# A change to a kernel

A Trainium2 kernel in raw Bass. Each change is traced through the code before it is run; then its result is given, and at the end why.

## The kernel

This version passes the check below. Parts that the changes do not touch are left out, as marked.

~~~python
import concourse.bass as bass
from concourse import mybir
from contextlib import ExitStack
F32, F16, BF16, I32 = mybir.dt.float32, mybir.dt.float16, mybir.dt.bfloat16, mybir.dt.int32
ALU = mybir.AluOpType
ACT = mybir.ActivationFunctionType
AX = mybir.AxisListType
P = 128
E1, F1, FS = 8, 352, 1408
LANES = P // E1
TE = F1 // LANES
TS = FS // P
TILES = TE + TS
Q_BITS = 8
B, T, N = 8, 256, 512
NC = N // P
HEADS, DH = 16, 32
HPC = P // DH
# ... lines 19 to 25 left out
def layer0(nc, dram, xs, wk, w_qkv, w_split):
    ctx = ExitStack()
    with ctx:
        sb = lambda n, s, d=F32: ctx.enter_context(nc.sbuf_tensor(n, s, d))
# ... lines 30 to 34 left out
        w_out = sb("w_out", [P, NC, N])
        w_up = sb("w_up", [P, NC, H0])
        w_dn = sb("w_dn", [P, HC, N])
        hid = sb("hid", [P, HC, T])
# ... lines 39 to 51 stand in the diff
        b_up, b_dn, b_scan, g_q, g_k = vecs[:, 44:60], sb("b_dn", [P, NC]), sb("b_scan", [P, NC]), vecs[:, 60:61], vecs[:, 61:62]
        eps = vecs[:, 62:63]
# ... lines 54 to 60 left out
        nmax = sb("nmax", [P, HPC, 2])
        psum_e = sb("psum_e", [P, HEADS, 2])
        rinv = sb("rinv", [P, HEADS, 2])
        late = sb("late", [P, N + H0 + NC * T])
# ... lines 65 to 72 stand in the diff
        names = ("x_in xs_in emb_in qkv_in wo_in lora vec_in coupling_in codes0 codes1 "
                 "eye gch mm_ss amps "
                 "p_nrm p_qk p_hr p_v p_s p_t p_pv p_wo p_up p_dn "
                 "a_sqx a_rstd a_sq a_hr a_v a_exp a_oT a_up "
# ... lines 77 to 88 stand in the diff
        n = ffn_quad[-1][-1] + 1
        assert n == ffn_last[0] and ffn_last[-1] == 2 * HC - 1
        @block.sync
        def _(sp):
            sp.dma_start(vecs[:, 0:62], dram["vecs"]).then_inc(S["vec_in"], 16)
            sp.dma_start(b_dn[:], dram["b_dn"]).then_inc(S["vec_in"], 16)
            sp.dma_start(b_scan[:], dram["b_scan"]).then_inc(S["vec_in"], 16)
            sp.dma_start(w_emb[:], dram["w_emb"]).then_inc(S["emb_in"], 16)
            sp.wait_ge(S["qkv_in"], 16)
            for half, factors in enumerate((lora_up, lora_dn)):
                sp.dma_start(factors, dram["lora"][half]).then_inc(S["lora"], 16)
            for h in range(PIECES):
# ... lines 101 to 103 left out
                if h < PIECES // 2:
                    cols = slice(h % 2 * PIECE, h % 2 * PIECE + PIECE)
                    sp.dma_start(codes[u], dram["up_q"][:, h // 2, cols]).then_inc(codes_in[u], 16)
                    for half in range(2):
                        sp.dma_start(scales[u][half * 64:half * 64 + 64, :],
                                     dram["up_s"][2 * (h // 2) + half, cols].partition_broadcast(64)).then_inc(codes_in[u], 16)
                else:
                    hc = 2 * (h - PIECES // 2)
                    sp.dma_start(codes[u], dram["dn_q"][:, hc:hc + 2, :].rearrange("p a n -> p (a n)")).then_inc(codes_in[u], 16)
                    for a in range(2):
                        for half in range(2):
                            sp.dma_start(scales[u][half * 64:half * 64 + 64, a * N:(a + 1) * N],
                                         dram["dn_s"][2 * (hc + a) + half].partition_broadcast(64)).then_inc(codes_in[u], 16)
                if h == 1:
# ... lines 118 to 148 stand in the diff
            pl.memset(eps, 1e-6).then_inc(S["gch"], 1)
# ... lines 150 to 153 left out
            pl.affine_select(out=hv, in_=hv, compare_op=ALU.is_ge, fill=0.0, base=0,
                             pattern=[[-DH, HPC], [0, DH]], channel_multiplier=1).then_inc(S["gch"], 1)
# ... lines 156 to 205 stand in the diff
            act.wait_ge(S["emb_in"], 16)
            act.dma_start(w_qkv[:], dram["w_qkv"]).then_inc(S["qkv_in"], 16)
# ... lines 208 to 211 left out
            def relu(n, j):
                act.wait_ge(S["p_up"], n * RELUS + j + 1)
# ... lines 214 to 220 stand in the diff
                act.wait_ge(S["achain"], b * 5 + 1)
                act.activation(rs[:, 1, :], rs[:, 0, :], ACT.Exp, scale=-0.5).then_inc(S["a_rstd"], 1)
                def square(c):
                    act.wait_ge(S["p_qk"], b * NC + c + 1)
                    act.activation(sqh[:, c % 2], G[c % 2][:].rearrange("p (a t) -> p a t", a=2), ACT.Square).then_inc(S["a_sq"], 1)
                square(0)
                for c in range(NC):
                    if c + 1 < NC:
                        square(c + 1)
                    act.wait_ge(S["p_hr"], b * NC + c + 1)
                    act.activation(rh[:, c % 2], Rb[c % 2][:].rearrange("p (a t) -> p a t", a=2), ACT.Ln, scale=1.0 / DH, bias=eps).then_inc(S["achain"], 1)
                    act.wait_ge(S["achain"], b * 5 + 2 + c)
                    act.activation(rh[:, c % 2], rh[:, c % 2], ACT.Exp, scale=-0.5).then_inc(S["a_hr"], 1)
                    if ffn and c in (0, 2):
                        relu(b - 1, c // 2)
# ... lines 236 to 241 stand in the diff
                            relu(b - 1, part // 2)
                def exps(h):
                    act.wait_ge(S["d_max"], b * HEADS + h + 1)
                    for qc in range(2):
# ... lines 246 to 251 stand in the diff
                for c in range(NC):
                    exps(HPC * c)
                    exps(HPC * c + 1)
                    if c:
                        gathered(c - 1)
                    relus(ffn_quad[c][0:2])
                    exps(HPC * c + 2)
                    relus(ffn_quad[c][2:3])
                    exps(HPC * c + 3)
                    relus(ffn_quad[c][3:])
# ... lines 262 to 269 stand in the diff
        def _(pe):
            mm = nc.tensor.matmul
# ... lines 272 to 313 left out
            def batch(b, ffn):
# ... lines 315 to 406 left out
        def _(dve):
            count = [0]
            def link(ins, at=None):
                count[0] += 1
                ins.then_inc(S["chain"], 1)
                dve.wait_ge(S["chain"], count[0] if at is None else at + count[0])
# ... lines 413 to 422 left out
            def restore(h):
# ... lines 424 to 426 left out
                dve.scalar_tensor_tensor(scales[u], codes[u], 7.5, scales[u], ALU.subtract, ALU.mult).then_inc(S["scaled"], 1)
                dve.wait_ge(S["mm_lora"], h + 1)
                dve.wait_ge(S["scaled"], h + 1)
                for i in range(2):
                    if h < PIECES // 2:
                        dst = w_up[:, h // 2, h % 2 * PIECE + i * 512:h % 2 * PIECE + (i + 1) * 512]
                    else:
# ... lines 434 to 446 stand in the diff
                dve.wait_ge(S["a_rstd"], b + 1)
                link(dve.tensor_tensor(xn[:], xb, rs[:, 1:2, :].to_broadcast([P, NC, T]), ALU.mult), at)
                for c in range(NC):
                    ins = dve.tensor_scalar(xn[:, c, :], xn[:, c, :], amp[:, c, bass.ds(b, 1)], ss[:, NC + c, bass.ds(b, 1)], ALU.mult, ALU.add)
                ins.then_inc(S["d_xn"], 1)
                for c in range(NC):
# ... lines 453 to 458 stand in the diff
                    dve.tensor_reduce(nmax[:, h % HPC, :], X[h % HPC][:].rearrange("p (a t) -> p a t", a=2), AX.X, ALU.max, negate=True).then_inc(S["d_max"], 1)
                def normed(h):
                    dve.wait_ge(S["a_exp"], b * HEADS + h + 1)
                    dve.reciprocal(rinv[:, h, :], psum_e[:, h, :]).then_inc(S["d_rinv"], 1)
# ... lines 463 to 466 left out
                def turned(h):
                    dve.wait_ge(S["p_t"], b * HEADS + h + 1)
# ... lines 469 to 474 stand in the diff
                    row_max(h + 1)
# ... lines 476 to 487 left out
                for i in range(2):
# ... lines 489 to 491 left out
                    dve.tensor_tensor(x1[:, 2 * i:2 * i + 2, :].rearrange("p a t -> p (a t)"), Rb[i][:], oT[:, 2 * i:2 * i + 2, :].rearrange("p a t -> p (a t)"), ALU.add).then_inc(S["d_x1"], 1)
                if ffn:
# ... lines 494 to 501 stand in the diff
NG = T // G
GT = G * B
W = NC * B
# ... lines 505 to 517 left out
def layer1(nc, dram, xs, wk, cT, w_split, out):
    ctx = ExitStack()
    with ctx:
        sb = lambda n, s, d=F32: ctx.enter_context(nc.sbuf_tensor(n, s, d))
# ... lines 522 to 526 left out
        unshift = sb("unshift", [P, NC])
# ... lines 528 to 538 left out
        trace = sb("trace", [P, NC, G + 1, B])
        tokens = trace[:, :, 1:G + 1, :]
# ... lines 541 to 547 stand in the diff
        rt = sb("rt", [P, 2, E1 + 1]); top = sb("top", [P, 2, 8]); topi = sb("topi", [P, 2, 8], mybir.dt.uint32); topf = sb("topf", [P, 2, 8])
# ... lines 549 to 555 stand in the diff
        pact = ctx.enter_context(nc.psum_tensor("pact", [P, 512], F32))
# ... lines 557 to 559 left out
        pd = [ctx.enter_context(nc.psum_tensor(f"pd{i}", [P, 512], F32)) for i in range(2)]
        pr_ = ctx.enter_context(nc.psum_tensor("prouter", [P, 512], F32))
# ... lines 562 to 568 stand in the diff
        S = {n: sem("l1_" + n) for n in names}
        wsem = [S["wg0"], S["wg1"]]; dsem = [S["wd0"], S["wd1"]]
        block = ctx.enter_context(nc.Block())
        v3 = lambda ap: ap.rearrange("p (c b) -> p c b", b=B)
        xv = xs[:, 0:NC * B * T].rearrange("p (c b t) -> p c b t", c=NC, b=B)
# ... lines 574 to 576 left out
        def walk(eng, step, last_tile):
            with eng.Fori(0, G // 2) as i:
                for u in range(2):
                    step(None, i, u, 2 * i + u, True, False, False)
            def group(seg, scan, old):
                if old:
                    last_tile(seg - 1)
                for i in range(2):
                    for u in range(2):
                        step(seg, i, u, G + seg * G + 2 * i + u, scan, True, old)
                with eng.Fori(2, G // 2) as i:
                    for u in range(2):
                        step(seg, i, u, G + seg * G + 2 * i + u, scan, True, old)
            group(0, True, False)
            with eng.Fori(1, NG - 1) as seg:
                group(seg, True, True)
            group(NG - 1, False, True)
            last_tile(NG - 1)
        def gate_row(i, u):
            return (i * 3) // 32 if u else (i * 3 - 3) // 32
        @block.sync
        def _(sp):
            sp.dma_start(b_scan[:], dram["b_scan"]).then_inc(S["vin"], 16)
            sp.dma_start(wr[:], dram["w_router"]).then_inc(S["vin"], 16)
            sp.dma_start(state[0][:], dram["cond"]).then_inc(S["vin"], 16)
            sp.dma_start(qraw[:], dram["cond"]).then_inc(S["vin"], 16)
            def load_up(tile, slot, done):
# ... lines 604 to 615 stand in the diff
                sp.dma_start(out[:, :, bass.ds(seg * G, G), :], oo[:]).then_inc(S["stored"], 16)
            def group(seg, old):
# ... lines 618 to 640 left out
        def _(pl):
# ... lines 642 to 664 left out
            K = 8
# ... lines 666 to 672 left out
            def step(seg, i, u, t, scan, tile, old):
                if not scan:
                    return
                at = 2 + t * K
# ... lines 677 to 681 left out
                pl.sem_inc(S["plseq"], 1)
# ... lines 683 to 687 left out
                pl.sem_inc(S["plseq"], 1)
# ... lines 689 to 694 left out
                pl.sem_inc(S["plseq"], 1)
# ... lines 696 to 700 left out
                pl.sem_inc(S["plseq"], 1)
# ... lines 702 to 704 left out
                pl.sem_inc(S["plseq"], 1)
# ... lines 706 to 709 left out
                pl.sem_inc(S["plseq"], 1)
# ... lines 711 to 713 left out
        def _(act):
# ... lines 715 to 722 left out
            def step(seg, i, u, t, scan, tile, old):
                for s in range(4):
# ... lines 725 to 733 left out
                    first = tile and isinstance(i, int) and i == 0
                    if s == 0 and (scan or (first and u == 0)):
                        if not scan:
                            act.wait_ge(S["clip_ready"], T + 1)
                        if first and u == 1:
                            act.wait_ge(S["q_low"], 2 * seg + 2)
                        slot = G if first and u == 0 else 2 * i + u
                        act.activation(trace[:, :, bass.ds(slot, 1), :].rearrange("p c o b -> p c (o b)"), v3(state[0][:]), ACT.Identity).then_inc(S["traced"], 1)
                    if tile:
                        at = (i, u, s) if isinstance(i, int) else None
                        if at == (0, 0, 0):
                            act.wait_ge(S["traced"], seg * G + G + 1)
                            act.activation(qg[:].rearrange("p c (t b) -> p c t b", b=B), tokens, ACT.Identity, scale=kp[:, 7:8]).then_inc(S["copied"], 1)
# ... lines 747 to 753 stand in the diff
                                ins = act.activation(ex[:, c, E1:E1 + 1], rt[:, c, E1:E1 + 1], ACT.Exp, scale=-1.0)
                            ins.then_inc(S["rt_exp"], 1)
                        if at == (0, 1, 1):
                            silu(seg * TILES)
# ... lines 758 to 768 stand in the diff
            pe.wait_ge(S["eye"], 2)
# ... lines 770 to 772 left out
            pe.sem_inc(S["up_done"], 2)
            pe.sem_inc(S["dn_done"], 2)
# ... lines 775 to 780 left out
            def gate(slot, n, ks):
                if 0 in ks:
                    pe.wait_ge(wsem[slot], 16 * loads(slot, n))
                    pe.wait_ge(S["ha_ready"], n[0] * TILES + n[1] + 1)
                    pe.wait_ge(S["q_low"], 2 * n[0] + 2)
                ins = split_product(pg, slot, 0, ks)
                if NC - 1 in ks:
                    ins.then_inc(S["gate_done"], 1)
            def up(slot, n, ks):
                if 0 in ks:
                    pe.wait_ge(S["hb_ready"], n[0] * TILES + n[1] + 1)
                ins = split_product(pu, slot, 1, ks)
                if NC - 1 in ks:
                    ins.then_inc(S["up_done"], 1)
            def down(slot, seg, j, dloads, ms_):
                if 0 in ms_:
# ... lines 797 to 804 stand in the diff
                seg, i = n[0], n[2]
                return seg * (17 if slot == 0 else 16) + i + 1
            def down_loads(u, seg, i):
                return 16 * (seg * 17 + i + 1) if u else 16 * (seg * 16 + i)
            def step(seg, i, u, t, scan, tile, old):
                if tile:
                    n = (seg, 2 * i + u, i)
                    def part(j, ms_):
                        g = seg if j < G // 2 else seg - 1
# ... lines 814 to 833 stand in the diff
                        pe.wait_ge(S["th_ready"], t * 4 + s + 1)
# ... lines 835 to 845 left out
            def route(seg, c):
                if c == 0:
                    pe.wait_ge(S["copied"], seg + 1)
                for k in range(NC):
                    ins = mm(pr_[:, 16 * c:16 * c + E1 + 1], qg[:, k, c * P:(c + 1) * P], wr[:, k, :], start=(k == 0), stop=(k == NC - 1))
                if c:
                    ins.then_inc(S["rt_mm"], 1)
            def spread_gates(seg):
                pe.wait_ge(S["rt_wide"], seg + 1)
                for r in range(2):
                    for c in range(2):
                        ins = nc.tensor.transpose(pr_[:, r * GT + c * P:r * GT + (c + 1) * P], wide[:, c, r, :], ident[:])
# ... lines 858 to 864 stand in the diff
                n = (seg, TILES - 1, 16)
                gate(0, n, [0, 1, 2, 3])
                up(0, n, [0, 1, 2, 3])
# ... lines 868 to 872 left out
        def _(dve):
            setup = [0]
            def link(ins, wait=True):
                setup[0] += 1
                ins.then_inc(S["rchain"], 1)
                if wait:
                    dve.wait_ge(S["rchain"], setup[0])
# ... lines 880 to 897 left out
            for row in (cq[:, 4, :], c2[:, 2, :], c3[:, 1, :], c4[:]):
                link(dve.tensor_scalar(row, row, kp[:, 11:12], None, ALU.mult), False)
            dve.wait_ge(S["vin"], 64)
            link(dve.tensor_scalar(unshift[:], b_scan[:], -1.0, ALPHA / BETA, ALU.mult, ALU.add))
# ... lines 902 to 913 stand in the diff
            def step(seg, i, u, t, scan, tile, old):
# ... lines 915 to 920 left out
                at = (i, u) if tile and isinstance(i, int) else None
# ... lines 922 to 924 left out
                for s in range(4):
                    gap, idle, late = [], [], []
                    n = 2 * i + u
                    if at == (0, 0):
# ... lines 929 to 937 stand in the diff
                    elif at == (0, 1):
                        idle.append(router[1 + s])
                        if old:
                            late.append(lambda: sums(seg - 1, s))
                        if s == 1:
                            late.append(lambda: act_gate(seg * TILES, True))
# ... lines 944 to 958 stand in the diff
                        dve.wait_ge(S["t32_ready"], t * 4 + s + 1)
                        dve.tensor_tensor(th[:, :, 1, :], v3(t32), th[:, :, 0, :], ALU.subtract).then_inc(S["tl_ready"], 1)
# ... lines 961 to 975 left out
                        dve.tensor_reduce(nxt[:], pscan[:, 0:3, 0:W].rearrange("p a w -> p w a"), AX.X, ALU.add).then_inc(S["q_ready"], 1)
# ... lines 977 to 981 left out
            def act_gate(n, at_once=False):
                if at_once:
                    dve.wait_ge(S["hb_ready"], n + 1)
                dve.wait_ge(S["sg_ready"], n + 1)
                dve.scalar_tensor_tensor(ha[:], sg[:], 1.0, pg[:, 0:GT], ALU.add, ALU.mult).then_inc(S["ha_ready"], 1)
# ... lines 987 to 1012 stand in the diff
                base_ = setup[0]
# ... lines 1014 to 1018 left out
                def largest():
                    dve.wait_ge(S["rt_mm"], seg + 1)
                    chain(dve.tensor_copy(rt[:], pr_[:, 0:32].rearrange("p (c e) -> p c e", c=2)[:, :, 0:E1 + 1]))
                    dve.sem_inc(S["dveseq"], 1)
# ... lines 1023 to 1038 left out
                def weights():
# ... lines 1040 to 1051 left out
                def spread():
                    dve.wait_ge(S["rt_tr"], seg + 1)
                    chain(dve.tensor_copy(gates[:].rearrange("p a t -> p (a t)"), pr_[:]))
                    dve.sem_inc(S["dveseq"], 1)
                    assert k[0] == RL, k
# ... lines 1057 to 1072 stand in the diff
def arranged(inputs, np):
    g = lambda n: np.asarray(inputs[n])
    rows = lambda a: a.reshape(a.shape[0] // P, P, *a.shape[1:])
    part = lambda a: np.moveaxis(rows(a), 0, 1)
    up_q, dn_q = g("L0_ffn_w_up_q").T, g("L0_ffn_w_down_q").T
    a = {
# ... lines 1079 to 1083 left out
        "vecs": np.concatenate([part(g("cond_2048").T).reshape(P, NC * B), part(g("L0_cond_b_emb")), part(g("L0_cond_g_norm")),
                                part(g("L0_ffn_b_up")), np.tile(g("L0_cond_g_q"), HPC)[:, None], np.tile(g("L0_cond_g_k"), HPC)[:, None]], 1),
# ... lines 1086 to 1091 left out
    down = np.concatenate([g("L1_ffn_Wd").reshape(E1, TE, LANES, N).transpose(1, 0, 2, 3).reshape(TE, P, N), g("L1_ffn_Sd").reshape(TS, P, N)], 0)
    a["w_tiles"] = np.concatenate([columns("L1_ffn_Wg", "L1_ffn_Sg"), columns("L1_ffn_Wu", "L1_ffn_Su"), down], 2)
# ... lines 1094 to 1097 left out
def kernel(**inputs):
# ... lines 1099 to 1103 left out
    arrays, dram = {}, {}
    for name, a in arranged(inputs, _np).items():
        arrays[f"in_{name}"] = a
        dram[name] = nc.dram_tensor(f"in_{name}", a.shape, _mybir.dt.from_np(a.dtype), kind="ExternalInput").ap()
# ... lines 1108 to 1111 left out
~~~

## The check

Each version is built for the chip and then run in the instruction-level simulator with its race detector on. The run must end, and the outputs must be finite and agree with the reference within bounds. A version can fail by a data race, a semaphore race, a deadlock, NaN or inf, wrong values, a read of memory that it has not written, or a refusal by the build. The simulator fills memory that was never written with NaN and refuses most reads of bytes that still belong to an earlier tile. The race detector takes semaphore waits and drains, with what follows from them, as order. Queue order serves between TensorE's matmuls and transposes, except in the row-tile case below; on another engine it does not order a compute instruction's write after an earlier compute instruction's read, whatever the distance. It also counts as data races, when nothing orders them, two engines on one PSUM bank and 32-partition quadrant, reads included; two matmuls from different row tiles of one tiling mode into one bank and quadrant; and two Pool instructions in which different Q7 cores both read or both write the same 16 partitions, the cores being counted from each operand's start partition. A wait on an engine's compute instruction covers its earlier compute instructions. Most reads of SBUF or PSUM bytes last written under another tensor's name are refused, padding included.

## Change 1, to the kernel above

~~~diff
--- before.py
+++ after.py
@@ -39,13 +39,12 @@
         staging = hid[:].rearrange("p a t -> p (a t)")
         codes = [staging[:, u * 2048:u * 2048 + PIECE].bitcast(I32) for u in range(2)]
         scales = [staging[:, u * 2048 + PIECE:u * 2048 + 2 * PIECE] for u in range(2)]
-        work = sb("work", [P, 5 * NC * T])
-        sq = work[:, 0:1024].rearrange("p (c t) -> p c t", c=NC)
-        xn = work[:, 1024:2048].rearrange("p (c t) -> p c t", c=NC)
-        sqh = work[:, 2048:3072].rearrange("p (u a t) -> p u a t", u=2, a=2)
-        rh = work[:, 3072:4096].rearrange("p (u a t) -> p u a t", u=2, a=2)
-        prT = work[:, 2048:4096].rearrange("p (u a t) -> p u a t", u=HPC, a=2)
-        v = work[:, 4096:5120].rearrange("p (a n) -> p a n", a=2)
+        work = sb("work", [P, 4 * NC * T])
+        sq = xn = work[:, 0:1024].rearrange("p (c t) -> p c t", c=NC)
+        sqh = work[:, 1024:2048].rearrange("p (u a t) -> p u a t", u=2, a=2)
+        rh = work[:, 2048:3072].rearrange("p (u a t) -> p u a t", u=2, a=2)
+        prT = work[:, 1024:3072].rearrange("p (u a t) -> p u a t", u=HPC, a=2)
+        v = work[:, 3072:4096].rearrange("p (a n) -> p a n", a=2)
         vecs = sb("vecs", [P, 64])
         condT = vecs[:, 0:NC * B].rearrange("p (c b) -> p c b", b=B)
         b_emb, g_norm = vecs[:, 32:40], vecs[:, 40:44]
@@ -65,8 +64,10 @@
         x1 = late[:, 0:NC * T].rearrange("p (c t) -> p c t", c=NC)
         oT = late[:, N + H0:].rearrange("p (c t) -> p c t", c=NC)
         lora_up, lora_dn = late[0:R, 0:N + H0], late[32:32 + R, 0:N + H0]
-        half_in = [sb(f"half_in{a}", [P, N]) for a in range(2)]
-        half_out = [sb(f"half_out{a}", [P, 2, N], F16) for a in range(2)]
+        part_in = [sb(f"part_in{a}", [P, N]) for a in range(3)]
+        part_out = [sb(f"part_out{a}", [P, 2, N], F16) for a in range(3)]
+        third = part_in[2][:, 0:N // 2].bitcast(F16)
+        largest = late[:, NC * T:NC * T + 3 * TILES]
         bank = [ctx.enter_context(nc.psum_tensor(f"l0bank{i}", [P, 512], F32)) for i in range(8)]
         X, Ob, D = bank[0:4], bank[4:6], bank[6:8]
         G, Rb = X[0:2], X[2:4]
@@ -77,12 +78,16 @@
                  "d_xn d_qk d_max d_rinv d_pn d_pt d_x1 d_x2 "
                  "chain achain seq plseq "
                  "mm_lora scaled stage "
-                 "half_in0 half_in1 half_out0 half_out1 half_read half_split plmul summed gmax").split()
+                 "part_in0 part_in1 part_in2 part_out0 part_out1 part_out2 part_hi part_done part_third widest gmax wscale").split()
         S = {n: sem("l0_" + n) for n in names}
         block = ctx.enter_context(nc.Block())
         xv = xs[:, 0:NC * B * T].rearrange("p (c b t) -> p c b t", c=NC, b=B)
         codes_in = [S["codes0"], S["codes1"]]
-        half_loaded, half_stored = [S["half_in0"], S["half_in1"]], [S["half_out0"], S["half_out1"]]
+        part_loaded, part_stored = [S[f"part_in{a}"] for a in range(3)], [S[f"part_out{a}"] for a in range(3)]
+        SHARE = TILES // 3
+        PARTS = 3 * SHARE
+        def tile_of(b, first, k):
+            return (b - first) * SHARE + k // 3
         RELUS = HC // 2
         ffn_norm, ffn_qk, ffn_last = [0, 1, 2], [3, 4], [29, 30, 31]
         ffn_quad = [list(range(5 + 6 * c, 11 + 6 * c)) for c in range(NC)]
@@ -118,31 +123,46 @@
                     sp.dma_start(xv[:, :, 1:, :], dram["x"][:, :, 1:, :]).then_inc(S["xs_in"], 16)
                 if h == 3:
                     sp.dma_start(w_out[:], dram["w_out"]).then_inc(S["wo_in"], 16)
-            def load_half(tile, a, reads):
-                sp.wait_ge(S["half_read"], reads)
+            def load_part(tile, a, reads):
+                sp.wait_ge(S["part_done"], reads)
                 sp.sem_inc(S["seq"], 1)
-                sp.dma_start(half_in[a][:], dram["w_tiles"][bass.ds(tile, 1), :, a * N:(a + 1) * N].rearrange("o p n -> (o p) n")).then_inc(half_loaded[a], 16)
+                sp.dma_start(part_in[a][:], dram["w_tiles"][bass.ds(tile, 1), :, a * N:(a + 1) * N].rearrange("o p n -> (o p) n")).then_inc(part_loaded[a], 16)
             with sp.Fori(0, TILES) as tile:
-                for a in range(2):
-                    load_half(tile, a, 2 * tile + a + 1)
-            with sp.Fori(0, TILES) as tile:
-                for a in range(2):
-                    load_half(tile, a, 2 * TILES + 2 * tile + a + 1)
-                for a in range(2):
-                    sp.wait_ge(S["half_split"], 2 * tile + a + 1)
+                for a in range(3):
+                    load_part(tile, a, 3 * tile + a + 1)
+            def load_again(tile, a):
+                if a == 2:
+                    sp.wait_ge(part_stored[2], 32 * tile + 32)
                     sp.sem_inc(S["seq"], 1)
-                    sp.dma_start(w_split[bass.ds(tile, 1), :, a * 2 * N:(a + 1) * 2 * N].rearrange("o p n -> (o p) n"),
-                                 half_out[a][:].rearrange("p h n -> p (h n)")).then_inc(half_stored[a], 16)
+                load_part(tile, a, 3 * TILES + 3 * tile + a + 1)
+            def store_part(tile, a):
+                sp.wait_ge(S["part_done"], 3 * TILES + 3 * tile + a + 4)
+                sp.sem_inc(S["seq"], 1)
+                sp.dma_start(w_split[bass.ds(tile, 1), :, a * 2 * N:(a + 1) * 2 * N].rearrange("o p n -> (o p) n"),
+                             part_out[a][:].rearrange("p h n -> p (h n)")).then_inc(part_stored[a], 16)
+                if a == 2:
+                    sp.wait_ge(S["part_third"], tile + 1)
+                    sp.sem_inc(S["seq"], 1)
+                    sp.dma_start(w_split[bass.ds(tile, 1), :, 6 * N:7 * N].rearrange("o p n -> (o p) n"), third).then_inc(part_stored[2], 16)
+            for a in range(3):
+                load_again(0, a)
+            with sp.Fori(0, TILES - 1) as tile:
+                for a in range(3):
+                    store_part(tile, a)
+                    load_again(tile + 1, a)
+            for a in range(3):
+                store_part(TILES - 1, a)
             sp.wait_ge(S["p_v"], 2 * B)
             sp.dma_start(w_qkv[:, :, 0:N], dram["coupling"]).then_inc(S["coupling_in"], 16)
             sp.wait_ge(S["coupling_in"], 16)
             for a in range(2):
-                sp.wait_ge(half_stored[a], 16 * TILES + 16)
+                sp.wait_ge(part_stored[a], 16 * TILES + 16)
+            sp.wait_ge(part_stored[2], 32 * TILES + 32)
         @block.gpsimd
         def _(pl):
-            pl.sem_inc(S["half_read"], 2)
-            for a in range(2):
-                pl.sem_inc(half_stored[a], 16)
+            pl.sem_inc(S["part_done"], 3)
+            for a in range(3):
+                pl.sem_inc(part_stored[a], 32 if a == 2 else 16)
             pl.memset(ones[:], 1.0).then_inc(S["gch"], 1)
             pl.memset(ident[:], 0.0).then_inc(S["gch"], 1)
             pl.memset(headones[:], 1.0).then_inc(S["gch"], 1)
@@ -156,50 +176,24 @@
             pl.wait_ge(S["gch"], 6)
             pl.affine_select(out=hv, in_=hv, compare_op=ALU.is_ge, fill=0.0, base=DH - 1,
                              pattern=[[DH, HPC], [0, DH]], channel_multiplier=-1).then_inc(S["eye"], 1)
-            bound, size = half_out[0][:].rearrange("p h n -> p (h n)").bitcast(F32), half_out[1][:].rearrange("p h n -> p (h n)").bitcast(F32)
-            pl.memset(bound, 0.0).then_inc(S["summed"], 1)
-            with pl.Fori(0, TILES) as tile:
-                for a in range(2):
-                    n = 2 * tile + a
-                    pl.wait_ge(half_loaded[a], 16 * tile + 16)
-                    pl.wait_ge(S["summed"], n + 1)
-                    pl.sem_inc(S["plseq"], 1)
-                    pl.tensor_scalar(size, half_in[a][:], 0.0, 2.0, ALU.max, ALU.mult).then_inc(S["plmul"], 1)
-                    pl.wait_ge(S["plmul"], n + 1)
-                    pl.tensor_tensor(size, size, half_in[a][:], ALU.subtract).then_inc(S["half_read"], 1)
-                    pl.wait_ge(S["half_read"], n + 3)
-                    pl.tensor_tensor(bound, bound, size, ALU.add).then_inc(S["summed"], 1)
-            pl.wait_ge(S["summed"], 2 * TILES + 1)
+            pl.wait_ge(S["widest"], 1)
             steps = [0]
             def link(ins):
                 steps[0] += 1
                 ins.then_inc(S["gmax"], 1)
                 pl.wait_ge(S["gmax"], steps[0])
-            width = N // 2
-            while width >= 1:
-                one, other = bound[:, 0:width], bound[:, width:2 * width]
-                link(pl.tensor_tensor(one, one, other, ALU.subtract))
-                link(pl.tensor_scalar(one, one, 0.0, None, ALU.max))
-                link(pl.tensor_tensor(one, one, other, ALU.add))
-                width //= 2
-            link(pl.tensor_copy(wk[:, 2:3], bound[:, 0:1]))
             link(pl.partition_all_reduce(wk[:, 2:3], wk[:, 2:3], P, bass.bass_isa.ReduceOp.max))
             link(pl.tensor_scalar(wk[:, 2:3], wk[:, 2:3], 2.0 ** -100, None, ALU.max))
             ki = wk[:].bitcast(I32)
             link(pl.tensor_scalar(ki[:, 2:3], ki[:, 2:3], 2.0 ** -23, None, ALU.mult))
             link(pl.tensor_scalar(ki[:, 0:1], ki[:, 2:3], -2.0 ** 23, float((254 + 13) << 23), ALU.mult, ALU.add))
             link(pl.tensor_scalar(ki[:, 1:2], ki[:, 2:3], 2.0 ** 23, float((13 + Q_BITS) << 23), ALU.mult, ALU.subtract))
+            pl.sem_inc(S["wscale"], 1)
             with pl.Fori(0, TILES) as tile:
-                for a in range(2):
-                    pl.wait_ge(half_loaded[a], 16 * (TILES + tile) + 16)
-                    pl.wait_ge(half_stored[a], 16 * tile + 16)
-                    pl.sem_inc(S["plseq"], 1)
-                    pl.tensor_scalar(half_out[a][:, 0, :], half_in[a][:], wk[:, 0:1], None, ALU.mult)
-                    pl.tensor_scalar(half_in[a][:], half_in[a][:], wk[:, 0:1], None, ALU.mult).then_inc(S["plmul"], 1)
-                    pl.wait_ge(S["plmul"], 2 * TILES + 2 * tile + a + 1)
-                    pl.tensor_tensor(half_out[a][:, 1, :], half_in[a][:], half_out[a][:, 0, :], ALU.subtract).then_inc(S["half_split"], 1)
-                    pl.wait_ge(S["half_split"], 2 * tile + a + 1)
-                    pl.sem_inc(S["half_read"], 1)
+                pl.wait_ge(S["part_done"], 3 * TILES + 3 * tile + 6)
+                pl.wait_ge(part_stored[2], 32 * tile + 32)
+                pl.sem_inc(S["plseq"], 1)
+                pl.tensor_scalar(third, part_out[2][:, 0, :], 2.0 ** -11, None, ALU.mult).then_inc(S["part_third"], 1)
         @block.scalar
         def _(act):
             act.dma_start(xv[:, :, 0, :], dram["x"][:, :, 0, :]).then_inc(S["x_in"], 16)
@@ -214,7 +208,12 @@
                 for i in range(2):
                     ins = act.activation(hid[:, 2 * j + i, :], D[j % 2][:, i * T:(i + 1) * T], ACT.Relu, bias=b_up[:, 2 * j + i:2 * j + i + 1])
                 ins.then_inc(S["a_up"], 1)
-            def batch(b, ffn):
+            def high(b, k):
+                tile, a = tile_of(b, 4, k), k % 3
+                act.wait_ge(part_loaded[a], 16 * (TILES + tile) + 16)
+                act.wait_ge(part_stored[a], 32 * tile + 32 if a == 2 else 16 * tile + 16)
+                act.activation(part_out[a][:, 0, :], part_in[a][:], ACT.Identity, scale=wk[:, 0:1]).then_inc(S["part_hi"], 1)
+            def batch(b, ffn, weights=None):
                 act.activation(sq[:], xv[:, :, bass.ds(b, 1), :].rearrange("p c o t -> p c (o t)"), ACT.Square).then_inc(S["a_sqx"], 1)
                 act.wait_ge(S["p_nrm"], b + 1)
                 act.activation(rs[:, 0, :], Ob[0][:, 0:T], ACT.Ln, scale=1.0 / N, bias=eps).then_inc(S["achain"], 1)
@@ -236,6 +235,8 @@
                 for i in range(2):
                     act.wait_ge(S["p_v"], b * 2 + i + 1)
                     act.activation(v[:, i, :], Ob[i][:], ACT.Copy).then_inc(S["a_v"], 1)
+                if weights == "split":
+                    high(b, 0)
                 def relus(parts):
                     for part in parts:
                         if ffn and part < HC and part % 2:
@@ -246,6 +247,9 @@
                         ins = act.activation(pr[:, h % HPC, qc, :], X[h % HPC][:, qc * T:(qc + 1) * T], ACT.Exp,
                                              bias=nmax[:, h % HPC, qc:qc + 1], accum_out=psum_e[:, h, qc:qc + 1])
                     ins.then_inc(S["a_exp"], 1)
+                    if weights == "split":
+                        for k in range(2 * h + 1, 2 * h + 3):
+                            high(b, k)
                 def gathered(c):
                     act.wait_ge(S["p_pv"], b * NC + c + 1)
                     act.activation(oT[:, c, :], Ob[c % 2][:, 0:T], ACT.Copy).then_inc(S["a_oT"], 1)
@@ -262,8 +266,12 @@
                 gathered(NC - 1)
             batch(0, False)
             act.wait_ge(S["xs_in"], 16)
-            with act.Fori(1, B) as b:
+            with act.Fori(1, 4) as b:
                 batch(b, True)
+            act.wait_ge(S["wscale"], 1)
+            with act.Fori(4, 7) as b:
+                batch(b, True, "split")
+            batch(7, True)
             for j in range(RELUS):
                 relu(B - 1, j)
         @block.tensor
@@ -434,13 +442,22 @@
                         dst = w_dn[:, 2 * (h - PIECES // 2) + i, :]
                     ins = dve.tensor_tensor(dst, D[i][:], scales[u][:, i * 512:(i + 1) * 512], ALU.add)
                 ins.then_inc(S["stage"], 1)
+            def part_max(b, k):
+                tile, a = tile_of(b, 1, k), k % 3
+                dve.wait_ge(part_loaded[a], 16 * tile + 16)
+                dve.tensor_reduce(largest[:, bass.ds(3 * tile + a, 1)], part_in[a][:], AX.X, ALU.max, apply_absolute_value=True).then_inc(S["part_done"], 1)
+            def part_low(b, k):
+                tile, a = tile_of(b, 4, k), k % 3
+                dve.wait_ge(S["part_hi"], 3 * tile + a + 1)
+                dve.scalar_tensor_tensor(part_out[a][:, 1, :], part_in[a][:], wk[:, 0:1], part_out[a][:, 0, :], ALU.mult, ALU.subtract).then_inc(S["part_done"], 1)
             def second(n, i):
                 dve.wait_ge(S["p_dn"], n * 2 + i + 1)
                 for c in (2 * i, 2 * i + 1):
                     slot = xv[:, c, bass.ds(n, 1), :].rearrange("p o t -> p (o t)")
                     ins = dve.scalar_tensor_tensor(slot, D[i][:, (c % 2) * T:(c % 2 + 1) * T], bias2[:, c:c + 1], slot, ALU.add, ALU.add)
                 ins.then_inc(S["d_x2"], 1)
-            def batch(b, ffn):
+            def batch(b, ffn, weights=None):
+                part = {"max": part_max, "split": part_low, None: lambda b, k: None}[weights]
                 count[0] = 0
                 at = base + b * KD
                 xb = xv[:, :, bass.ds(b, 1), :].rearrange("p c o t -> p c (o t)")
@@ -453,6 +470,7 @@
                     dve.wait_ge(S["a_hr"], b * NC + c + 1)
                     dve.scalar_tensor_tensor(qk[:, c, 0, :], G[c % 2][:, 0:T], g_q, rh[:, c % 2, 0, :], ALU.mult, ALU.mult)
                     dve.tensor_tensor(qk[:, c, 1, :], G[c % 2][:, T:2 * T], rh[:, c % 2, 1, :], ALU.mult).then_inc(S["d_qk"], 1)
+                part(b, 0)
                 def row_max(h):
                     if h % HPC == 0:
                         dve.wait_ge(S["p_s"], b * NC + h // HPC + 1)
@@ -469,6 +487,8 @@
                     dve.tensor_copy(prT[:, h % HPC].rearrange("p a t -> p (a t)"), X[h % HPC][:]).then_inc(S["d_pt"], 1)
                     if not ffn:
                         restore(h)
+                    part(b, 2 * h + 1)
+                    part(b, 2 * h + 2)
                 for c in range(NC):
                     h = HPC * c
                     row_max(h)
@@ -494,8 +514,13 @@
                     second(b - 1, 1)
                 assert count[0] == KD
             batch(0, False)
-            with dve.Fori(1, B) as b:
-                batch(b, True)
+            with dve.Fori(1, 4) as b:
+                batch(b, True, "max")
+            dve.wait_ge(S["part_done"], 3 * TILES + 3)
+            dve.tensor_reduce(wk[:, 2:3], largest, AX.X, ALU.max).then_inc(S["widest"], 1)
+            with dve.Fori(4, 7) as b:
+                batch(b, True, "split")
+            batch(7, True)
             for i in range(2):
                 second(B - 1, i)
 G = 32
@@ -541,7 +566,7 @@
         qg = sb("qg", [P, NC, GT])
         qh = sb("qh", [P, 2, NC, GT], F16)
         wgu = sb("wgu", [P, 2, 2, 2, NC, P], F16)
-        wd = sb("wd", [P, 2, N])
+        wd = sb("wd", [P, 2, 3, N], F16)
         wr = sb("wr", [P, NC, E1 + 1])
         ident = sb("ident1", [P, P])
         lanes = sb("lanes", [P, E1])
@@ -549,7 +574,7 @@
         ex = sb("ex", [P, 2, E1 + 1]); es = sb("es", [P, 2, 4]); msk = sb("msk", [P, 2, 2, E1]); wide = sb("wide", [P, 2, 2, P])
         neg = sb("neg", [P, 2])
         gates = sb("gates", [P, 2, GT])
-        sg = sb("sg", [P, GT]); ha = sb("ha", [P, GT]); hb = sb("hb", [P, GT]); hg = sb("hg", [P, 2, GT])
+        sg = sb("sg", [P, GT]); ha = sb("ha", [P, GT]); hb = sb("hb", [P, GT]); hp = sb("hp", [P, GT]); hg = sb("hg", [P, 2, 2, GT], F16)
         oo = sb("oo", [P, NC, G, B])
         pscan = ctx.enter_context(nc.psum_tensor("pscan", [P, 4, 256], F32))
         sq, cub = pscan[:, 3, 0:W], pscan[:, 3, W:2 * W]
@@ -562,7 +587,7 @@
         names = ("vin eye par mx scale_rdy coef "
                  "th_ready t32_ready sq_ready tl_ready ic_ready q_ready clip_ready lin_ready e_ready "
                  "traced copied q_high q_low "
-                 "wg0 wg1 wd0 wd1 gate_done up_done dn_done sg_ready ha_ready hb_ready hid_ready "
+                 "wg0 wg1 wd0 wd1 gate_done up_done dn_done sg_ready ha_ready hb_ready hp_ready hi_ready hid_ready moved "
                  "out_ready stored "
                  "rt_mm rt_max rt_exp rt_wide rt_tr "
                  "dchain pchain rchain spseq plseq dveseq").split()
@@ -604,12 +629,12 @@
                 sp.wait_ge(S["up_done"], done)
                 sp.sem_inc(S["spseq"], 1)
                 sp.dma_start(wgu[:, slot].rearrange("p a h c f -> p (a h c f)"),
-                             w_split[bass.ds(tile, 1), :, :].rearrange("o p n -> (o p) n")).then_inc(wsem[slot], 16)
+                             w_split[bass.ds(tile, 1), :, 0:4 * N].rearrange("o p n -> (o p) n")).then_inc(wsem[slot], 16)
             def load_down(tile, slot, done):
                 sp.wait_ge(S["dn_done"], done)
                 sp.sem_inc(S["spseq"], 1)
-                sp.dma_start(wd[:, slot, :],
-                             dram["w_tiles"][bass.ds(tile, 1), :, 2 * N:3 * N].rearrange("o p n -> (o p) n")).then_inc(dsem[slot], 16)
+                sp.dma_start(wd[:, slot].rearrange("p h n -> p (h n)"),
+                             w_split[bass.ds(tile, 1), :, 4 * N:7 * N].rearrange("o p n -> (o p) n")).then_inc(dsem[slot], 16)
             def store(seg):
                 sp.wait_ge(S["out_ready"], seg * NC + NC)
                 sp.sem_inc(S["spseq"], 1)
@@ -747,7 +772,13 @@
                         elif at == (0, 0, 1):
                             act.wait_ge(S["up_done"], seg * TILES + 2)
                             act.activation(qh[:, 0].rearrange("p c (t b) -> p c t b", b=B), tokens, ACT.Identity, scale=kp[:, 10:11]).then_inc(S["q_high"], 1)
-                        elif at == (0, 1, 0):
+                        elif at == (0, 0, 2) and old:
+                            hidden_high(seg - 1, TILES - 1, 0)
+                        if old and at is not None and at[0:2] == (0, 1):
+                            moved(seg - 1, s)
+                        if at == (1, 0, 0):
+                            hidden_high(seg, 0, 0)
+                        if at == (0, 1, 0):
                             act.wait_ge(S["rt_max"], seg + 1)
                             for c in range(2):
                                 act.activation(ex[:, c, 0:E1], rt[:, c, 0:E1], ACT.Exp, bias=neg[:, c:c + 1], accum_out=es[:, c, 0:1])
@@ -758,11 +789,28 @@
                         elif at == (0, 1, 3):
                             silu(seg * TILES + 1)
                         elif s == 2 and (at is None or at[0] > 0):
+                            hidden_high(seg, 2 * i + u - 1, 1 - u)
                             silu(seg * TILES + 2 * i + u)
             def silu(n):
                 act.wait_ge(S["gate_done"], n + 1)
                 act.activation(sg[:], pg[:, 0:GT], ACT.Tanh, scale=half).then_inc(S["sg_ready"], 1)
-            walk(act, step, lambda seg: silu(seg * TILES + TILES - 1))
+            def hidden_high(seg, j, slot):
+                n = seg * TILES + j
+                act.wait_ge(S["hp_ready"], n + 1)
+                act.wait_ge(S["dn_done"], n + 2 if isinstance(j, int) and j == 0 else n + 1)
+                act.activation(hg[:, slot, 0, :], hp[:], ACT.Identity, scale=2.0 ** -11).then_inc(S["hi_ready"], 1)
+            def moved(seg, c):
+                act.wait_ge(S["dn_done"], seg * TILES + TILES + 2)
+                act.wait_ge(S["stored"], 16 * seg + 16)
+                act.activation(oo[:, c], pd[c // 2][:, (c % 2) * GT:(c % 2 + 1) * GT].rearrange("p (t b) -> p t b", b=B), ACT.Identity,
+                               scale=wk[:, 5:6], bias=unshift[:, c:c + 1]).then_inc(S["moved"], 1)
+            def last_tile(seg):
+                hidden_high(seg, TILES - 2, 1)
+                silu(seg * TILES + TILES - 1)
+            walk(act, step, last_tile)
+            hidden_high(NG - 1, TILES - 1, 0)
+            for c in range(NC):
+                moved(NG - 1, c)
         @block.tensor
         def _(pe):
             mm = nc.tensor.matmul
@@ -797,8 +845,9 @@
                     pe.wait_ge(S["hid_ready"], seg * TILES + j + 1)
                     pe.wait_ge(dsem[slot], dloads)
                 for m in ms_:
-                    ins = mm(pd[m // 2][:, (m % 2) * GT:(m % 2 + 1) * GT], wd[:, slot, m * P:(m + 1) * P], hg[:, slot, :],
-                             start=False, stop=False, skip_group_check=True)
+                    for w, h in ((0, 0), (1, 0), (2, 1)):
+                        ins = mm(pd[m // 2][:, (m % 2) * GT:(m % 2 + 1) * GT], wd[:, slot, w, m * P:(m + 1) * P], hg[:, slot, h, :],
+                                 start=False, stop=False, skip_group_check=True)
                 if NC - 1 in ms_:
                     ins.then_inc(S["dn_done"], 1)
             def loads(slot, n):
@@ -814,20 +863,20 @@
                         down(j % 2, g, j, down_loads((j + 1) % 2, g, (j + 1) // 2), ms_)
                     slots = [lambda: (down(u, seg, 2 * i + u - 2, None, [3]), gate(u, n, [0, 1])),
                              lambda: (gate(u, n, [2, 3]), up(u, n, [0])),
-                             lambda: (up(u, n, [1, 2]), down(1 - u, seg, 2 * i + u - 1, down_loads(u, seg, i), [0])),
-                             lambda: (up(u, n, [3]), down(1 - u, seg, 2 * i + u - 1, None, [1, 2]))]
+                             lambda: up(u, n, [1, 2, 3]),
+                             lambda: down(1 - u, seg, 2 * i + u - 1, down_loads(u, seg, i), [0, 1, 2])]
                     if isinstance(i, int) and (i, u) == (0, 0):
                         slots = [lambda: (part(TILES - 3, [3]), part(TILES - 2, [0, 1])) if old else None,
                                  lambda: (part(TILES - 2, [2, 3]) if old else None, route(seg, 0)),
-                                 lambda: (route(seg, 1), part(TILES - 1, [0]) if old else None),
-                                 lambda: part(TILES - 1, [1, 2, 3]) if old else None]
+                                 lambda: route(seg, 1),
+                                 lambda: part(TILES - 1, [0, 1, 2, 3]) if old else None]
                     elif isinstance(i, int) and (i, u) == (0, 1):
                         slots = [lambda: gate(0, (seg, 0, 0), [0, 1, 2, 3]),
                                  lambda: up(0, (seg, 0, 0), [0, 1, 2, 3]),
                                  lambda: (spread_gates(seg), gate(1, n, [0, 1, 2, 3])),
                                  lambda: up(1, n, [0, 1, 2, 3])]
                     elif isinstance(i, int) and (i, u) == (1, 0):
-                        slots[0] = lambda: (clear(seg, old), part(0, [0, 1]), gate(0, n, [0, 1]))
+                        slots[0] = lambda: (clear(seg, old), gate(0, n, [0, 1]), part(0, [0, 1]))
                         slots[1] = lambda: (part(0, [2, 3]), gate(0, n, [2, 3]), up(0, n, [0]))
                 for s in range(4):
                     if scan:
@@ -858,7 +907,7 @@
                 ins.then_inc(S["rt_tr"], 1)
             def clear(seg, old):
                 if old:
-                    pe.wait_ge(S["out_ready"], seg * NC)
+                    pe.wait_ge(S["moved"], seg * NC)
                 for i in range(2):
                     mm(pd[i][:], zeros[:, 0:P], zeros[:], start=True, stop=False, skip_group_check=True)
             def last_tile(seg):
@@ -902,12 +951,18 @@
             link(dve.tensor_scalar(pst[:], state[0][:], BETA, ALPHA, ALU.mult, ALU.subtract))
             for q in (state[0], qraw):
                 link(dve.tensor_scalar(q[:], q[:], kp[:, 3:4], 1 / RK[3], ALU.mult, ALU.mult))
-            link(dve.tensor_scalar(wk[:, 3:4], wk[:, 1:2], 0.5, None, ALU.mult))
+            link(dve.tensor_scalar(wk[:, 3:4], wk[:, 1:2], 0.5, None, ALU.mult), False)
+            link(dve.tensor_scalar(wk[:, 6:7], wk[:, 0:1], 2.0 ** 60, None, ALU.min))
+            link(dve.tensor_tensor(wk[:, 6:7], wk[:, 6:7], wk[:, 6:7], ALU.mult))
+            link(dve.reciprocal(wk[:, 7:8], wk[:, 6:7]), False)
+            link(dve.tensor_scalar(wk[:, 4:5], wk[:, 6:7], wk[:, 1:2], 2.0 ** -28, ALU.mult, ALU.mult))
+            link(dve.tensor_scalar(wk[:, 5:6], wk[:, 7:8], wk[:, 1:2], 2.0 ** 47, ALU.mult, ALU.mult))
             dve.sem_inc(S["scale_rdy"], 1)
             dve.sem_inc(S["q_ready"], 1)
             dve.sem_inc(S["clip_ready"], 1)
             dve.sem_inc(S["ha_ready"], 1)
             dve.sem_inc(S["hb_ready"], 1)
+            dve.sem_inc(S["hi_ready"], 1)
             dve.sem_inc(S["stored"], 16)
             K = 8
             router = []
@@ -929,9 +984,11 @@
                         if old and s == 0:
                             idle.append(lambda: hidden_up(seg - 1, TILES - 1, True))
                         if old and s == 1:
-                            idle.append(lambda: hidden_gate(seg - 1, TILES - 1, 0, 1))
+                            idle.append(lambda: hidden_gate(seg - 1, TILES - 1, 1))
                         if s == 2:
                             idle.append(lambda: low_parts(seg, 0))
+                            if old:
+                                late.append(lambda: hidden_low(seg - 1, TILES - 1, 0))
                             late.append(lambda: low_parts(seg, 1))
                         if s == 3:
                             idle.append(router[0])
@@ -944,15 +1001,17 @@
                         if s == 2:
                             late.append(lambda: hidden_up(seg, 0, True))
                         if s == 3:
+                            late.append(lambda: hidden_gate(seg, 0, 0))
                             late.append(lambda: act_gate(seg * TILES + 1, True))
                     elif tile:
                         if s == 0:
                             if at == (1, 0):
-                                gap.append(lambda: hidden_gate(seg, 0, 0, 0))
+                                idle.append(lambda: hidden_low(seg, 0, 0))
                             late.append(lambda: hidden_up(seg, n - 1, at == (1, 0)))
                         if s == 1:
-                            late.append(lambda: hidden_gate(seg, n - 1, 1 - u, gate_row(i, u)))
+                            late.append(lambda: hidden_gate(seg, n - 1, gate_row(i, u)))
                         if s == 2:
+                            late.append(lambda: hidden_low(seg, n - 1, 1 - u))
                             late.append(lambda: act_gate(seg * TILES + n))
                     if scan:
                         nxt = state[s + 1] if s < 3 else qraw
@@ -987,26 +1046,28 @@
             def hidden_up(seg, j, at_once=False):
                 n = seg * TILES + j
                 if at_once and not (isinstance(n, int) and n == 0):
-                    dve.wait_ge(S["hid_ready"], n)
+                    dve.wait_ge(S["hp_ready"], n)
                 dve.wait_ge(S["up_done"], n + 3)
                 dve.wait_ge(S["ha_ready"], n + 2)
                 dve.scalar_tensor_tensor(hb[:], pu[:, 0:GT], wk[:, 1:2], ha[:], ALU.mult, ALU.mult).then_inc(S["hb_ready"], 1)
-            def hidden_gate(seg, j, slot, row):
+            def hidden_gate(seg, j, row):
                 n = seg * TILES + j
                 dve.wait_ge(S["hb_ready"], n + 2)
-                dve.wait_ge(S["dn_done"], n + 2 if isinstance(j, int) and j == 0 else n + 1)
+                dve.wait_ge(S["hi_ready"], n + 1)
                 g = gates[:, bass.ds(row, 1), :].rearrange("p o t -> p (o t)") if not isinstance(row, int) else gates[:, row, :]
-                dve.scalar_tensor_tensor(hg[:, slot, :], hb[:], wk[:, 1:2], g, ALU.mult, ALU.mult).then_inc(S["hid_ready"], 1)
+                dve.scalar_tensor_tensor(hp[:], hb[:], wk[:, 4:5], g, ALU.mult, ALU.mult).then_inc(S["hp_ready"], 1)
+            def hidden_low(seg, j, slot):
+                n = seg * TILES + j
+                dve.wait_ge(S["hi_ready"], n + 2)
+                dve.scalar_tensor_tensor(hg[:, slot, 1, :], hg[:, slot, 0, :], -2.0 ** 11, hp[:], ALU.mult, ALU.add).then_inc(S["hid_ready"], 1)
             def low_parts(seg, half):
                 if half == 0:
                     dve.wait_ge(S["q_high"], seg + 1)
                 c = slice(2 * half, 2 * half + 2)
                 dve.scalar_tensor_tensor(qh[:, 1, c].rearrange("p c (t b) -> p c t b", b=B), tokens[:, c], kp[:, 10:11], qh[:, 0, c].rearrange("p c (t b) -> p c t b", b=B), ALU.mult, ALU.subtract).then_inc(S["q_low"], 1)
             def sums(seg, c):
-                dve.wait_ge(S["dn_done"], seg * TILES + TILES + 2)
-                dve.wait_ge(S["stored"], 16 * seg + 16)
-                dve.scalar_tensor_tensor(oo[:, c], pd[c // 2][:, (c % 2) * GT:(c % 2 + 1) * GT].rearrange("p (t b) -> p t b", b=B), unshift[:, c:c + 1],
-                                         xv[:, c, :, bass.ds(seg * G, G)].rearrange("p b t -> p t b"), ALU.add, ALU.add).then_inc(S["out_ready"], 1)
+                dve.wait_ge(S["moved"], seg * NC + c + 1)
+                dve.tensor_tensor(oo[:, c], oo[:, c], xv[:, c, :, bass.ds(seg * G, G)].rearrange("p b t -> p t b"), ALU.add).then_inc(S["out_ready"], 1)
             RL = 10
             def route(seg):
                 k = [0]
@@ -1057,16 +1118,18 @@
                 return [largest, chosen, weights, widened, spread]
             def last_tile(seg):
                 hidden_up(seg, TILES - 2)
-                hidden_gate(seg, TILES - 2, 1, 1)
+                hidden_gate(seg, TILES - 2, 1)
+                hidden_low(seg, TILES - 2, 1)
                 act_gate(seg * TILES + TILES - 1)
             walk(dve, step, last_tile)
             hidden_up(NG - 1, TILES - 1, True)
-            hidden_gate(NG - 1, TILES - 1, 0, 1)
+            hidden_gate(NG - 1, TILES - 1, 1)
+            hidden_low(NG - 1, TILES - 1, 0)
             for c in range(NC):
                 sums(NG - 1, c)
 def build(nc, dram, out):
-    w_split = nc.dram_tensor("w_split", (TILES, P, 4 * N), F16, kind="Internal").ap()
-    with nc.sbuf_tensor("xs", [P, NC * B * T + T], F32) as xs, nc.sbuf_tensor("wk", [P, 4], F32) as wk, \
+    w_split = nc.dram_tensor("w_split", (TILES, P, 7 * N), F16, kind="Internal").ap()
+    with nc.sbuf_tensor("xs", [P, NC * B * T + T], F32) as xs, nc.sbuf_tensor("wk", [P, 8], F32) as wk, \
             nc.sbuf_tensor("w_qkv", [P, NC, 3 * N], F32) as w_qkv:
         layer0(nc, dram, xs, wk, w_qkv, w_split)
         layer1(nc, dram, xs, wk, w_qkv[:, :, 0:N], w_split, out)
~~~

### Trace

1. Hunks in order.
- `work` drops to 4·NC·T; `sq` and `xn` become one view, while `sqh`, `rh`, `prT`, `v` move down 1024.
- `half_*` become `part_in`/`part_out` ×3; `third` is a view of `part_in[2]`, `largest` a view of `late`.
- Semaphores `part_*`, `widest`, `wscale` are new; SP gets load/store loops for three parts.
- Of the weight work, Pool keeps only the scale arithmetic and gets `third`; ACT gets `high`, DVE gets `part_max`/`part_low`; batches split 1–3, 4–6, 7.
- Layer 1: `wd` becomes fp16 [2,3,N], `hp` is added, `hg` becomes fp16 high/low. `hidden_high` and `moved` go on ACT, `hidden_low` on DVE. PE slots shift, `wk` grows to 8, `w_split` to 7N.

2. Counts. LANES=16, TE=22, TS=11, so TILES=33 and SHARE=11. `part(b,0)`, then `2h+1` and `2h+2` for h=0..15, gives k=0..32: 33 parts, 11 tiles per batch, 33 tiles over three batches. Both passes cover every part once.

3. Is a part overwritten while in use during the max pass? `part_done` starts at 3. Tile 0 waits 1, 2, 3; tile 1 a=0 waits 4, which is part 0's `tensor_reduce`. The last, tile 32 a=2, waits 99, the reduce of part 95. Final value is 102, matching `part_done, 3 * TILES + 3` before `widest`. `load_again(0,0)` waits 100, the reduce of part 96, the last user of slot 0. Closed.

4. Split pass. Part (0,0): ACT waits `part_loaded[0]` 544 and `part_stored[0]` 16 (initial), then writes high. DVE waits `part_hi` 1, writes low, and `part_done` is 103. `store_part(0,0)` waits 99+4=103; `load_again(1,0)` also waits 103. At tile 16 a=1, the store waits 99+48+5=152=102+50, and part 49 is the fiftieth. Last part: 99+96+6=201=102+99. Closed.

5. Does `third` clobber `part_in[2]`? Pool waits 105 for tile 0, after `part_low` of a=2, which is after ACT's read. The reload waits `part_stored[2]` 32·tile+32; for tile 1 that is 64, reached only when both stores (16 each) have landed. No wait sits at 48, so the two DMAs sharing the semaphore cannot satisfy one early. ACT's rewrite of `part_out[2]` waits 64 as well, which also covers Pool's read. Closed.

6. Can layer 0 deadlock? After `exps(h)`, ACT runs `high` for 2h+1 and 2h+2. Slot reuse makes 2h+2 need `part_low(2h-1)`, inside `turned(h-1)`. `a_exp` for h is incremented before `high`, so `normed(h)` may precede `turned(h-1)` safely; only `normed(h+1)` ahead of `turned(h-1)` would close a cycle. The interleaving is left out, so nothing printed forms a cycle. SP's `store_part(tile,2)` waits on Pool, which needs only `part_low` and earlier stores.

7. `sq = xn`. DVE's xn write follows `a_rstd`, which follows ACT's wait on `p_nrm`, so PE has finished reading sq. The next batch's Square follows `gathered(NC-1)`, a wait on `p_pv`; the projections reading xn precede those PE instructions, and a wait covers the earlier ones. `prT` overlaps `sqh` and `rh` exactly as before. Closed.

8. `largest` is `late[:,1024:1123]`. x1 ends at 1024 and oT begins at N+H0=2560 (HC=16). The lora rows lie there, but batch 0's `restore` waits `mm_lora` for every piece before DVE writes. All 99 columns are written before the reduce. `wk[:,2:3]` is DVE-written, then Pool waits `widest`; ACT waits `wscale` before reading `wk[:,0:1]`. Closed.

9. Space. Layer 0: work −4096 bytes, `part_in` +2048, `part_out` +2048, `wk` +16. Layer 1: `wd` +2048, `hp` +1024, `hg` 0. The growth is small and the total cannot be formed.

10. Numbers. wk0·wk1=2^-8. PE sums whi·h0 + wlo·h0 + (whi·2^-11)·h1, with h0=hp·2^-11 and h1=hp−2^11·h0, hence W·wk0·hp·2^-11. hp carries wk6·2^-28, and wk5=wk1·2^47/wk6: the exponents −11−28+47−8 total 0. With wk0 near 2^16, hp is about 2^4 times the hidden value, inside fp16 range. The `w_split` columns 4N:7N match `wd` order hi, lo, third. In the `wk` chain, each read of wk6 or wk7 follows a waited link. Closed.

11. Hidden pipeline. `hi_ready` starts at 1. `hidden_gate(n)` waits n+1 (ACT finished with the old hp), `hidden_high` waits `hp_ready` n+1, `hidden_low` waits n+2. For hg, `dn_done` starts at 2; tile n−2 gives n+1, and j=0 reuses slot 0 of tile n−1, hence n+2. Is hp overwritten while `hidden_low(n-1)` reads it on DVE? `hidden_gate(n)` waits `hb_ready` n+2, incremented by `hidden_up(n)`, issued after that low; it covers the read. hb against the earlier gate: the intervening `hidden_low` wait, or `at_once` on `hp_ready`, covers it.

12. Stage order. At (1,0) s=0, DVE idles on `hidden_low(seg,0,0)`, fed by ACT's (1,0,0) `hidden_high`, fed by hp from (0,1) s=3. PE's `part(0,...)` waits on it. Ordinary steps: low at s=2, PE down [0,1,2] at s=3, [3] at the next s=0. Tile 30's [3] falls at (0,0) s=0, 31 across s=0..1, 32 at s=3 after DVE's s=2 low. The final tile has matching tails on ACT and DVE. ACT's scan waits and the exact place of `idle` are left out.

13. Gates at (0,1) s=3: `hidden_gate(seg,0,0)` now follows `spread` within the stage. `chain(...)` there precedes `dveseq`; its body is left out, and the router's other links rely on it to order successive DVE instructions.

14. Output. `moved` waits all 33 downs and the previous store; `sums` waits `moved`; PE's `clear` waits `moved` seg·NC before touching the pd banks. This matters because the Trainium skill's PSUM page makes any two engines on one bank and quadrant a collision. ACT reads pd only during (0,1), when PE writes pg, pu and others. Operands are legal: fp16 outputs go to SBUF only, and Pool touches no PSUM.

15. Weighing: no printed line yields a fault. The riskiest new access is `third` over `part_in[2]`, closed by `sp.wait_ge(part_stored[2], 32 * tile + 32)`. Remaining doubt is in the unprinted DVE interleaving and in `chain`. The forecast is a pass.

Verdict before the run: it passes the check (chance of passing: 77 in 100).

### Result

The version passed the check. It also gave the right result on a Trainium2 chip.

## Why change 1 passed

A near version deadlocked:

~~~text
DeadlockException: Deadlock detected!
simulate(): machine quiescent with 17 timeline(s) still parked — deadlock:
  Core 0: DVE waits for ACT, ACT waits for SP, SP waits for DVE.
  The program has branches, so an instruction said to be still to come may never run.
  Core 0: DVE is stuck at I-3224 (Reciprocal, kernel.py:471): l0_a_exp (Sem129) is 67 and must be >= 68. ACT I-727 (Activation, kernel.py:238) adds 1 on each pass of its loop, and ACT is stuck in that loop at I-10373; 31 more instructions would add
~~~

From that version to this one:

~~~diff
--- before.py
+++ after.py
@@ -131,17 +131,26 @@
                 for a in range(3):
                     load_part(tile, a, 3 * tile + a + 1)
-            with sp.Fori(0, TILES) as tile:
+            def load_again(tile, a):
+                if a == 2:
+                    sp.wait_ge(part_stored[2], 32 * tile + 32)
+                    sp.sem_inc(S["seq"], 1)
+                load_part(tile, a, 3 * TILES + 3 * tile + a + 1)
+            def store_part(tile, a):
+                sp.wait_ge(S["part_done"], 3 * TILES + 3 * tile + a + 4)
+                sp.sem_inc(S["seq"], 1)
+                sp.dma_start(w_split[bass.ds(tile, 1), :, a * 2 * N:(a + 1) * 2 * N].rearrange("o p n -> (o p) n"),
+                             part_out[a][:].rearrange("p h n -> p (h n)")).then_inc(part_stored[a], 16)
+                if a == 2:
+                    sp.wait_ge(S["part_third"], tile + 1)
+                    sp.sem_inc(S["seq"], 1)
+                    sp.dma_start(w_split[bass.ds(tile, 1), :, 6 * N:7 * N].rearrange("o p n -> (o p) n"), third).then_inc(part_stored[2], 16)
+            for a in range(3):
+                load_again(0, a)
+            with sp.Fori(0, TILES - 1) as tile:
                 for a in range(3):
-                    if a == 2:
-                        sp.wait_ge(part_stored[2], 32 * tile + 32)
-                    load_part(tile, a, 3 * TILES + 3 * tile + a + 1)
-                for a in range(3):
-                    sp.wait_ge(S["part_done"], 3 * TILES + 3 * tile + a + 4)
-                    sp.sem_inc(S["seq"], 1)
-                    sp.dma_start(w_split[bass.ds(tile, 1), :, a * 2 * N:(a + 1) * 2 * N].rearrange("o p n -> (o p) n"),
-                                 part_out[a][:].rearrange("p h n -> p (h n)")).then_inc(part_stored[a], 16)
-                sp.wait_ge(S["part_third"], tile + 1)
-                sp.sem_inc(S["seq"], 1)
-                sp.dma_start(w_split[bass.ds(tile, 1), :, 6 * N:7 * N].rearrange("o p n -> (o p) n"), third).then_inc(part_stored[2], 16)
+                    store_part(tile, a)
+                    load_again(tile + 1, a)
+            for a in range(3):
+                store_part(TILES - 1, a)
             sp.wait_ge(S["p_v"], 2 * B)
             sp.dma_start(w_qkv[:, :, 0:N], dram["coupling"]).then_inc(S["coupling_in"], 16)
~~~

The easiest place to break is the split pass: ACT runs `high` for parts 2h+1 and 2h+2 before `exps(h+1)`, while DVE frees parts with `part_low` at the end of `turned(h)`.

In the near version SP loaded a tile's three parts, then stored all three. Its message has DVE at a Reciprocal, `normed`, with `l0_a_exp` at 67 and needing 68. That is b=4, h=3: 64+3 increments exist, so ACT has finished the Exp activations of `exps(2)`. The load for `high(4, 5)` needs no release after part 2, which `high(4, 3)` already had, so ACT, waiting for SP, is in `high(4, 6)`, tile 2, a=0, waiting for `part_loaded[0]` 576. SP reached that load only after storing tile 1, a=2, which waits for `part_done` 108. Parts 0 to 4 give 107. Part 5 is released in `turned(2)`; the lines that order it are left out, but the message, with DVE stuck at `normed(3)`, places it behind that. This matches "DVE waits for ACT, ACT waits for SP, SP waits for DVE".

Here `store_part(tile, a)` is followed directly by `load_again(tile + 1, a)`. Tile 2, a=0 waits for `part_done` 106, which is part 3, finished in `turned(1)`. Of DVE's releases, a part's reload then needs none later than that of the part three places earlier. SP waits for the third part's extra store before it reloads that slot, as in the near version, and later loads queue behind that wait.

The rule comes from the code and the message: SP runs its waits in order, so a wait placed before a load delays that load.

The trace in hindsight. The forecast was right. Step 6 decided it: "2h+2 need `part_low(2h-1)`", and only `normed(h+1)` ahead of `turned(h-1)` would close a cycle. It did not follow SP's order of stores and loads, which makes that true, and it left DVE's interleaving open as unprinted; the result settles that doubt. Step 14 is false in "ACT reads pd only during (0,1)": four more reads, `moved(NG-1, c)`, follow `walk`, after the last downs. Step 15 ranked `third` as riskiest; the near run points to the reload order. Steps 12 and 13 rested partly on left-out lines, and step 10's "near 2^16" on unprinted weight sizes; the pass leaves no fault there in the simulator.

To carry over. When work on a ring of buffers is spread into other engines' loops, count for each reload which release the loading queue has already waited for, and check that this release does not stand behind a wait, direct or through other engines, for something that the consumer does only after using that reload.
